# A change to a kernel

A Trainium2 kernel in raw Bass. Each change is traced through the code before it is run; then its result is given, and at the end why.

## The inputs

From the reference program:

~~~python
kernel_name = 'mk_seq_preln_d2_jaxref_r8_2a11ef'
~~~

The reference program's inputs, by name, type and shape:

~~~text
L0_attn_x: float32 [1, 1024, 256]
L0_attn_Wq: float32 [256, 256]
L0_attn_bq: float32 [256]
L0_attn_Wk: float32 [256, 256]
L0_attn_bk: float32 [256]
L0_attn_Wv: float32 [256, 256]
L0_attn_bv: float32 [256]
L0_attn_Wo: float32 [256, 256]
L0_attn_bo: float32 [256]
L0_ffn_wq_gate: int32 [704, 256]
L0_ffn_s_gate: float32 [704]
L0_ffn_wq_up: int32 [704, 256]
L0_ffn_s_up: float32 [704]
L0_ffn_wq_down: int32 [256, 704]
L0_ffn_s_down: float32 [256]
L1_attn_Wq: float32 [256, 256]
L1_attn_Wk: float32 [256, 256]
L1_attn_Wv: float32 [256, 256]
L1_attn_Wo: float32 [256, 256]
L1_ffn_gate_w: float32 [256, 768]
L1_ffn_up_w: float32 [256, 768]
L1_ffn_down_w: float32 [768, 256]
L1_ffn_gate_scale: float32 [768]
L1_ffn_up_scale: float32 [768]
L1_ffn_down_scale: float32 [256]
~~~

## The kernel

This version passes the check below. Parts that the changes do not touch are left out, as marked.

~~~python
from contextlib import ExitStack
import numpy as np
import concourse.bass as bass
from concourse import mybir
P = 128
T, C = 1024, 256
NH, HD = 16, 16
HID0, HID1 = 704, 768
NT = T // P
CH = 512
NC = T // CH
CJ = C // P
G = 4
NG = NH // G
TPC = CH // P
LAYERS = 2
HT = 6
NEG = -3.0e38
EPS = 1e-5
ZERO_POINT = 128.0
SCALE = float(HD) ** -0.5
F32, BF16, FP16, I32 = mybir.dt.float32, mybir.dt.bfloat16, mybir.dt.float16, mybir.dt.int32
ALU = mybir.AluOpType
ACT = mybir.ActivationFunctionType
AX_X = mybir.AxisListType.X
Q_PARTS = (0, 0, 0, 1, 1, 2)
K_PARTS = (0, 1, 2, 0, 1, 0)
QK_ROWS = len(Q_PARTS) * HD
ALIBI_ROWS = (3, 0)
MAX_ROWS = 2
K_MAX = [QK_ROWS + a for a in ALIBI_ROWS]
K_EXP = [k + MAX_ROWS for k in K_MAX]
def hid_rows(layer, ht):
    return min(P, (HID0, HID1)[layer] - ht * P)
def ring_a_jobs():
    jobs = []
    for L in range(LAYERS):
        jobs += [("xnT", L, t) for t in range(NT)]
        if L == 0:
            jobs += [("w1T", m) for m in range(4)]
            jobs += [(w, k) for w in ("gateT", "upT", "downT") for k in range(HT // 2)]
        jobs += [("onT", L, t) for t in range(NT)]
        if L == 0:
            jobs += [("ffnT", L, t) for t in range(NT)]
        jobs += [("gate", L, c, ht) for c in range(NC) for ht in range(HT)]
    return jobs
def ring_b_jobs():
    jobs = []
    for L in range(LAYERS):
# ... lines 50 to 61 left out
A_AT = {job: n for n, job in enumerate(ring_a_jobs())}
B_AT = {job: n for n, job in enumerate(ring_b_jobs())}
def max_items(c):
    items = []
    if c > 0:
        items += [(qt, 0, (h,), 0, CH * c) for qt in range(TPC) for h in range(G)]
    for qt in reversed(range(TPC)):
        keys = P * (qt + 1)
        per = CH // keys
        items += [(qt, 1, tuple(range(h, h + per)), CH * c, keys) for h in range(0, G, per)]
    return items
T_LAG = 3
LEAD = 22
RATIO = 3.6
def attention_order():
    entries = []
    waiting = []
    for cg in range(NC * NG):
        for n, it in enumerate(max_items(cg // NG)):
            entries.append(("max", cg, it))
            if waiting and n == T_LAG:
                entries.append(("turn", waiting.pop()))
        waiting.append(cg)
    entries.append(("turn", waiting.pop()))
    order, done = [], 0
    def upto(n):
        nonlocal done
        while done < min(n, len(entries)):
            order.append(entries[done])
            done += 1
    steps = exp_steps()
    turned = {e[1]: n + 1 for n, e in enumerate(entries) if e[0] == "turn"}
    for s, (cg, kt) in enumerate(steps):
        upto(max(int(LEAD + RATIO * s), turned[cg] + (3 if kt == 0 else 0)))
        order.append(("exp", s))
        if s >= 1:
            order.append(("pv", s - 1))
    upto(len(entries))
    order.append(("pv", len(steps) - 1))
    return order
def exp_steps():
    return [(cg, kt) for cg in range(NC * NG) for kt in range(TPC * (cg // NG + 1))]
STEPS = exp_steps()
ORDER = attention_order()
N_MAX = sum(e[0] in ("max", "turn") for e in ORDER)
LAST_STEP = {cg: max(s for s, x in enumerate(STEPS) if x[0] == cg) for cg in range(NC * NG)}
def step_span(s):
    cg, kt = STEPS[s]
    c, g = cg // NG, cg % NG
    return g, c, kt, max(kt * P - c * CH, 0), kt * P >= c * CH
def alibi_tail():
    bf16 = mybir.dt.np(BF16)
    start = 2.0 ** -0.5
    slopes = np.array([start * start ** i for i in range(NH)], np.float32)
    bias = slopes[:, None] * (np.arange(T, dtype=np.float32) - np.float32(T - 1))[None, :]
    rest = bias.astype(np.float32) / np.float32(SCALE)
    rows = []
    for _ in range(3):
        part = rest.astype(bf16)
        rows.append(part)
        rest = rest - part.astype(np.float32)
    rows += [np.ones((NH, T), bf16)] * MAX_ROWS
    return np.stack(rows)
def two_layer_kernel(nc, a, out, tail):
    with ExitStack() as ctx:
        def sb(name, shape, dt):
            return ctx.enter_context(nc.sbuf_tensor(name, shape, dt))
        def sem(name):
            return ctx.enter_context(nc.semaphore(name))
        ps = ctx.enter_context(nc.psum_tensor("ps", [P, 8, CH], F32))
# ... lines 132 to 137 left out
        qS = sb("qS", [P, NH, T], BF16)
        kS = sb("kS", [P, NH, T], BF16)
        v1 = sb("v1", [P, NT, NH, 2 * HD], F32)
        prob = sb("prob", [P, 3, G, CH], F32)
        oT = sb("oT", [P, NG, T], F32)
# ... lines 143 to 154 left out
        bo = sb("bo", [P, C], F32)
        flat = prob[:, :, :, :].rearrange("p r g q -> p (r g q)")
        g0 = flat[:, 0:2 * HT * C].rearrange("p (m k i) -> p m k i", m=2, k=HT)
        d0 = flat[:, 2 * HT * C:2 * HT * C + CJ * HID0].rearrange("p (j i) -> p j i", j=CJ)
        s0 = sb("s0", [P, 2, HT], F32)
        sd0 = sb("sd0", [P, CJ], F32)
        gu0T = sb("gu0T", [P, 2, CJ, HID0], F32)
        d0T = sb("d0T", [P, HT, C], F32)
        w8 = gu0T[:, :, :, :].rearrange("p m j i -> p (m j i)")[:, 0:CJ * HID1]
        w8m = d0T[:, :, :].rearrange("p k i -> p (k i)")
        gu1 = sb("gu1", [P, 2, CJ, HID1], FP16)
        d1 = w0[:, :, :, :].rearrange("p m j i -> p (m j i)")[:, 0:HT * C].rearrange("p (k i) -> p k i", k=HT)
        s1 = sb("s1", [P, 2, HT], F32)
        sd1 = sb("sd1", [P, C], F32)
        stats = sb("stats", [P, NT, 6], F32)
        mv = sb("mv", [P, NT, 2], F32)
        ve = sb("ve", [P, NT], F32)
        rstd = sb("rstd", [P, NT], F32)
        nhalf = sb("nhalf", [P, NT], F32)
        ident = sb("ident", [P, P], F32)
        identb = sb("identb", [P, P], BF16)
        mask_q = sb("mask_q", [P, P], BF16)
        mask_k = sb("mask_k", [P, P], BF16)
        fT = qS[:, :, :].rearrange("p h t -> p (h t)").bitcast(F32)[:, 0:HT * T].rearrange(
            "p (k t) -> p k t", k=HT)
        sg = rest
        qk_dram = [nc.dram_tensor(f"qk_scratch{L}", [2, 3, C, T], BF16, kind="Internal").ap() for L in range(LAYERS)]
        m_dram = nc.dram_tensor("m_scratch", [LAYERS, NC * NG, 2 * G * TPC, P], BF16, kind="Internal").ap()
        x_in = [sem(f"x_in{h}") for h in range(2)]
        w0_in = sem("w0_in")
        b0_in = sem("b0_in")
        w1_in = sem("w1_in")
        ffn0_in = sem("ffn0_in")
        ffn1s_in = sem("ffn1s_in")
        w8_in = sem("w8_in")
        tail_in = sem("tail_in")
        a_full, a_free = sem("a_full"), sem("a_free")
        b_full, b_free = sem("b_full"), sem("b_free")
        s_full, s_free = sem("s_full"), sem("s_free")
        m_full, m_free = sem("m_full"), sem("m_free")
        pv_done, o_taken = sem("pv_done"), sem("o_taken")
        consts, consts_step = sem("consts"), sem("consts_step")
        stats_done, rstd_done, xn_done = sem("stats_done"), sem("rstd_done"), sem("xn_done")
        rstd_step = sem("rstd_step")
        dve_step = sem("dve_step")
        hi_done, mid_done, lo_done = sem("hi_done"), sem("mid_done"), sem("lo_done")
        saved = [sem(f"saved{k}") for k in range(4)]
        stacked = [sem(f"stacked{mt}") for mt in range(CJ)]
        mneg_done, mT_done, m_saved, m_stacked = sem("mneg_done"), sem("mT_done"), sem("m_saved"), sem("m_stacked")
        ones_k = sem("ones_k")
        ffn0_w, ffn0_d = sem("ffn0_w"), sem("ffn0_d")
        w8_exp, w8_round, w8_step = sem("w8_exp"), sem("w8_round"), sem("w8_step")
# ... lines 207 to 212 left out
        block = ctx.enter_context(nc.Block())
        N_QK = CJ * 2 * NC
        N_STEP = len(STEPS)
        def attn_w(L, m):
            return w0[:, m] if L == 0 else w1T[:, m]
        @block.sync
        def _(sp):
            xin = a["L0_attn_x"].rearrange("o (t p) c -> p (o t) c", p=P)
            for h in range(2):
                sp.dma_start(x[:, 4 * h:4 * h + 4, :], xin[:, 4 * h:4 * h + 4, :]).then_inc(x_in[h], 16)
            sp.dma_start(kS[QK_ROWS:K_EXP[0], :, :], tail).then_inc(tail_in, 16)
            for m, n in enumerate(("Wq", "Wk", "Wv", "Wo")):
                sp.dma_start(w1r[:, m], a[f"L1_attn_{n}"].rearrange("(j p) i -> p j i", p=P)).then_inc(w1_in, 16)
            full = HID0 // P
            for m, n in enumerate(("gate", "up")):
                w = a[f"L0_ffn_wq_{n}"]
                sp.dma_start(g0[:, m, 0:full].bitcast(I32), w[0:full * P].rearrange("(k p) i -> p k i", p=P)).then_inc(ffn0_in, 16)
                sp.dma_start(g0[0:HID0 - full * P, m, full].bitcast(I32), w[full * P:HID0]).then_inc(ffn0_in, 16)
            sp.dma_start(d0[:, :, :].bitcast(I32), a["L0_ffn_wq_down"].rearrange("(j p) i -> p j i", p=P)).then_inc(ffn0_in, 16)
            for L in range(LAYERS):
                for mt in range(CJ):
                    for n in range(4):
# ... lines 235 to 237 left out
                        dst = qk_dram[L][w, :, mt * P:(mt + 1) * P, c * CH:(c + 1) * CH].rearrange("s p t -> p s t")
                        sp.dma_start(dst, parts[:, n]).then_inc(saved[n], 16)
                    for n in range(4):
                        sp.wait_ge(saved[n], 16 * (L * CJ + mt + 1))
# ... lines 242 to 246 left out
                for cg in range(NC * NG):
# ... lines 248 to 254 left out
                    if n:
                        sp.wait_ge(m_stacked, 16 * n)
                    sp.dma_start(dst, src).then_inc(m_stacked, 16)
            yout = out.rearrange("o (t p) c -> p (o t) c", p=P)
            for t in range(NT):
# ... lines 260 to 263 left out
        def _(pool):
            k = [0]
            def chain(ins):
                ins.then_inc(consts_step, 1)
                k[0] += 1
                pool.wait_ge(consts_step, k[0])
            nc.gpsimd.memset(nhalf[:], -0.5)
            nc.gpsimd.memset(ident[:], 0.0)
            nc.gpsimd.memset(identb[:], 0.0)
            nc.gpsimd.memset(mask_q[:], 0.0)
            chain(nc.gpsimd.memset(mask_k[:], 0.0))
            for m in (ident, identb):
                nc.gpsimd.affine_select(out=m[:], in_=m[:], compare_op=ALU.not_equal, fill=1.0, base=0,
                                        pattern=[[-1, P]], channel_multiplier=1)
            nc.gpsimd.affine_select(out=mask_q[:], in_=mask_q[:], compare_op=ALU.is_ge, fill=NEG, base=0,
                                    pattern=[[-1, P]], channel_multiplier=1)
            nc.gpsimd.affine_select(out=mask_k[:], in_=mask_k[:], compare_op=ALU.is_ge, fill=NEG, base=0,
                                    pattern=[[1, P]], channel_multiplier=-1).then_inc(consts, 1)
            def rstd_of(n):
                half = slice(4 * (n % 2), 4 * (n % 2) + 4)
                pool.wait_ge(stats_done, n + 1)
                nc.gpsimd.tensor_scalar(ve[:, half], mv[:, half, 1], EPS, None, ALU.add).then_inc(rstd_step, 1)
                pool.wait_ge(rstd_step, n + 1)
                nc.gpsimd.tensor_tensor(rstd[:, half], ve[:, half], nhalf[:, half], ALU.pow).then_inc(rstd_done, 1)
            rstd_of(0)
            rstd_of(1)
            pool.wait_ge(rstd_done, 2)
            chain(nc.gpsimd.memset(qS[QK_ROWS:QK_ROWS + ALIBI_ROWS[0], :, :], 1.0))
            nc.gpsimd.memset(v1[:, :, :, HD:2 * HD], 1.0).then_inc(consts, 1)
            pool.wait_ge(ffn0_in, 16 * 10)
            for m in range(2):
                for ht in range(HT):
                    r = hid_rows(0, ht)
                    w = g0[0:r, m, ht]
                    if m * HT + ht and (r < P or ht == 0):
                        pool.wait_ge(ffn0_w, m * HT + ht)
                    nc.gpsimd.tensor_scalar(w, w.bitcast(I32), -ZERO_POINT, s0[0:r, m, ht:ht + 1], ALU.add, ALU.mult).then_inc(ffn0_w, 1)
            pool.wait_ge(ffn0_w, 2 * HT)
            for j in range(CJ):
                nc.gpsimd.tensor_scalar(d0[:, j], d0[:, j].bitcast(I32), -ZERO_POINT, sd0[:, j:j + 1], ALU.add, ALU.mult).then_inc(ffn0_w, 1)
            pool.wait_ge(xn_done, NT)
            pool.wait_ge(b0_in, 16 * 4)
            for t in range(NT):
                nc.gpsimd.tensor_tensor(x[:, t], x[:, t], bo[:], ALU.add).then_inc(x_biased, 1)
            rstd_of(2)
            rstd_of(3)
            pool.wait_ge(b_full, B_AT["on", 0, 0] + 1)
            pool.wait_ge(rstd_done, 4)
            nc.gpsimd.memset(kS[K_MAX[1]:K_EXP[1], :, :], 1.0).then_inc(ones_k, 1)
            pool.wait_ge(ones_k, 1)
            rstd_of(4)
            rstd_of(5)
            pool.wait_ge(ffn1s_in, 16 * 3)
            w8_src = [a["L1_ffn_gate_w"].rearrange("(j p) i -> p j i", p=P),
                      a["L1_ffn_up_w"].rearrange("(j p) i -> p j i", p=P),
                      a["L1_ffn_down_w"].rearrange("(k p) i -> p k i", p=P)]
            for n in range(3):
                if n:
                    pool.wait_ge(w8_round, n)
                pool.dma_start(w8.rearrange("p (j i) -> p j i", j=w8_src[n].shape[1]), w8_src[n]).then_inc(w8_in, 16)
                pool.wait_ge(w8_exp, n + 1)
                chain(nc.gpsimd.tensor_scalar(w8m[:], w8m[:], 2.0 ** -6, 1.5 * 2.0 ** 20, ALU.max, ALU.mult))
                chain(nc.gpsimd.tensor_tensor(w8, w8, w8m[:], ALU.add))
                chain(nc.gpsimd.tensor_tensor(w8, w8, w8m[:], ALU.subtract))
                chain(nc.gpsimd.tensor_scalar(w8m[:], w8, 0.55 * 2.0 ** 120, 0.0, ALU.mult, ALU.mult))
                if n < 2:
                    dst = gu1[:, n].rearrange("p j i -> p (j i)")
                    nc.gpsimd.tensor_tensor(dst, w8, w8m[:], ALU.add).then_inc(w8_round, 1)
                else:
                    dst = d1[:, :, :].rearrange("p k i -> p (k i)")
                    chain(nc.gpsimd.tensor_tensor(dst, w8, w8m[:], ALU.add))
                    for ht in range(HT):
                        ins = nc.gpsimd.tensor_tensor(d1[:, ht], d1[:, ht], sd1[:], ALU.mult)
                    ins.then_inc(w8_round, 1)
            rstd_of(6)
            rstd_of(7)
        @block.tensor
        def _(pe):
            def take_a(job):
                n = A_AT[job]
                if n >= 4:
                    pe.wait_ge(a_free, n - 3)
                return ps[:, n % 4]
            def take_b(job):
                n = B_AT[job]
                if n >= 4:
                    pe.wait_ge(b_free, n - 3)
                return ps[:, 4 + n % 4]
            def ln_transposes(job, ln, L, take, full):
                for t in range(NT):
                    bank = take((job, L, t))
                    pe.wait_ge(xn_done, ln * NT + t + 1)
                    for j in range(CJ):
                        mmi = nc.tensor.transpose(bank[:, j * P:(j + 1) * P], xn[:, t, j * P:(j + 1) * P], ident[:])
                    mmi.then_inc(full, 1)
# ... lines 359 to 386 left out
            def max_scores(L, n, cg, item):
                c, g = cg // NG, cg % NG
                qt, part, heads, key0, keys = item
                bank = ps[:, 4 + n % 2]
                q0 = c * CH + qt * P
                for i, h in enumerate(heads):
                    span = bank[:, i * keys:(i + 1) * keys]
                    mmi = nc.tensor.matmul(span, qS[0:K_MAX[L], g * G + h, q0:q0 + P],
                                           kS[0:K_MAX[L], g * G + h, key0:key0 + keys], start=True, stop=part == 0)
                    if part == 1:
                        mmi = nc.tensor.matmul(span[:, keys - P:keys], identb[:], mask_q[:], start=False, stop=True)
                mmi.then_inc(m_full, 1)
            def exp_scores(L, s):
                g, c, kt, off, diagonal = step_span(s)
                q0 = c * CH
                for pair in range(G // 2):
                    n = 2 * (L * N_STEP + s) + pair
                    if n >= 2:
                        pe.wait_ge(s_free, n - 1)
                    for i in range(2):
                        h = g * G + 2 * pair + i
                        bank = ps[:, 2 * (n % 2) + i]
                        mmi = nc.tensor.matmul(bank[:, off:CH], kS[0:K_EXP[L], h, kt * P:(kt + 1) * P],
                                               qS[0:K_EXP[L], h, q0 + off:q0 + CH], start=True, stop=not diagonal)
                        if diagonal:
                            mmi = nc.tensor.matmul(bank[:, off:off + P], identb[:], mask_k[:], start=False, stop=True)
                    mmi.then_inc(s_full, 1)
            def times_v(L, s):
                g, c, kt, off, _ = step_span(s)
                cg = STEPS[s][0]
                n = L * N_STEP + s
                pe.wait_ge(s_free, 2 * (n + 1))
                if kt == 0 and L * NC * NG + cg >= 2:
                    pe.wait_ge(o_taken, L * NC * NG + cg - 1)
                bank = ps[:, 6 + cg % 2]
                for h in range(G):
                    mmi = nc.tensor.matmul(bank[32 * h:32 * h + 32, off:CH], v1[:, kt, g * G + h, :],
                                           prob[:, n % 3, h, off:CH], start=kt == 0, stop=s == LAST_STEP[cg])
                mmi.then_inc(pv_done, 1)
            def attention(L):
                m_n = L * N_MAX
                pe.wait_ge(a_free, A_AT["onT", L, 0])
                pe.wait_ge(b_free, B_AT["on", L, 0])
                loaded = set()
                for entry in ORDER:
                    if entry[0] == "max":
                        _, cg, item = entry
                        mt = cg % NG // 2
                        if mt not in loaded:
                            pe.wait_ge(stacked[mt], 16 * 12 * (L + 1))
                            loaded.add(mt)
                        if m_n >= 2:
                            pe.wait_ge(m_free, m_n - 1)
                        max_scores(L, m_n, cg, item)
                        m_n += 1
                    elif entry[0] == "turn":
                        cg = entry[1]
                        pe.wait_ge(m_free, m_n - 1)
                        pe.wait_ge(mneg_done, L * NC * NG + cg + 1)
                        nc.tensor.transpose(ps[0:2 * G * TPC, 4 + m_n % 2, 0:P // 2].bitcast(BF16),
                                            mneg[:, cg % 2].rearrange("p s h t -> p (s h t)"), identb[:]).then_inc(m_full, 1)
                        m_n += 1
                    elif entry[0] == "exp":
                        cg, kt = STEPS[entry[1]]
                        if kt == 0:
                            pe.wait_ge(m_stacked, 16 * (L * NC * NG + cg + 1))
                        exp_scores(L, entry[1])
                    else:
                        times_v(L, entry[1])
            def out_projection(L):
                pe.wait_ge(m_free, (L + 1) * N_MAX)
                pe.wait_ge(o_taken, (L + 1) * NC * NG)
                pe.wait_ge(s_free, 2 * (L + 1) * N_STEP)
                for t in range(NT + 2):
                    if t < NT:
                        bank = take_b(("on", L, t))
                        for g in range(NG):
                            mmi = nc.tensor.transpose(bank[:, g * P:(g + 1) * P], oT[:, g, t * P:(t + 1) * P], ident[:])
                        mmi.then_inc(b_full, 1)
                    if 1 <= t <= NT:
                        bank = take_a(("onT", L, t - 1))
                        pe.wait_ge(b_free, B_AT["on", L, t - 1] + 1)
                        for j in range(CJ):
                            mmi = nc.tensor.transpose(bank[:, j * P:(j + 1) * P], xn[:, t - 1, j * P:(j + 1) * P], ident[:])
                        mmi.then_inc(a_full, 1)
                    if t >= 2:
                        bank = take_b(("wo", L, t - 2))
                        pe.wait_ge(a_free, A_AT["onT", L, t - 2] + 1)
                        for j in range(CJ):
                            mmi = nc.tensor.matmul(bank[:, 0:C], onT[:, t % 2, j], attn_w(L, 3)[:, j, :], start=j == 0, stop=j == CJ - 1)
                        mmi.then_inc(b_full, 1)
            def ffn(L):
                for c in range(NC):
                    for ht in range(HT):
                        r = hid_rows(L, ht)
                        for m, (name, take, full) in enumerate((("gate", take_a, a_full), ("up", take_b, b_full))):
# ... lines 483 to 485 left out
                            if L == 1 and ht == 0:
                                pe.wait_ge(b_free, B_AT["ffnT", L, (c + 1) * TPC - 1] + 1)
                            if L == 0:
                                for j in range(CJ):
# ... lines 490 to 498 left out
                for t in range(NT):
                    bank = take_b(("down", L, t))
                    pe.wait_ge(f_done, (L * NC + t // TPC + 1) * HT)
                    if L == 1 and t == 0:
                        pe.wait_ge(w8_round, 3)
                    for ht in range(HT):
                        r = hid_rows(L, ht)
                        w = d0T if L == 0 else d1
                        mmi = nc.tensor.matmul(bank[:, 0:C], fT[0:r, ht, t * P:(t + 1) * P], w[0:r, ht, :],
                                               start=ht == 0, stop=ht == HT - 1)
                    mmi.then_inc(b_full, 1)
            pe.wait_ge(consts, 1)
            for L in range(LAYERS):
                ln_transposes("xnT", 2 * L, L, take_a, a_full)
                if L == 0:
                    pe.wait_ge(w0_in, 16 * 4)
                for mt in range(CJ):
                    for w in range(2):
                        for c in range(NC):
                            bank = take_b(("qk", L, mt, w, c))
                            pe.wait_ge(a_free, A_AT["xnT", L, (c + 1) * TPC - 1] + 1)
                            for j in range(CJ):
                                mmi = nc.tensor.matmul(bank[:, :], attn_w(L, w)[:, j, mt * P:(mt + 1) * P],
                                                       xnT[:, j, c * CH:(c + 1) * CH], start=j == 0, stop=j == CJ - 1)
                            mmi.then_inc(b_full, 1)
                if L == 0:
                    pe.wait_ge(consts, 2)
                for t in range(NT):
                    bank = take_b(("v", L, t))
                    for j in range(CJ):
                        mmi = nc.tensor.matmul(bank[:, 0:C], xnT[:, j, t * P:(t + 1) * P], attn_w(L, 2)[:, j, :],
                                               start=j == 0, stop=j == CJ - 1)
                    mmi.then_inc(b_full, 1)
                if L == 0:
                    weight_transposes()
# ... lines 534 to 539 left out
                if L == 1:
                    pe.wait_ge(w8_round, 2)
                ffn(L)
        @block.scalar
        def _(act):
# ... lines 545 to 558 left out
            def bank_a(job):
                n = A_AT[job]
                act.wait_ge(a_full, n + 1)
                return ps[:, n % 4]
            def drain_transposed(job, L):
                for t in range(NT):
                    bank = bank_a((job, L, t))
                    nc.scalar.copy(xnT[:, :, t * P:(t + 1) * P], bank[:, 0:C].rearrange("p (j t) -> p j t", j=CJ)).then_inc(a_free, 1)
            def qk_parts(L):
                for n in range(N_QK + 1):
                    if n < N_QK:
                        mt, w, c = n // 4, n // 2 % 2, n % 2
                        job = B_AT["qk", L, mt, w, c]
                        act.wait_ge(b_full, job + 1)
                        if L * N_QK + n >= 4:
                            act.wait_ge(saved[n % 4], 16 * (L * CJ + mt))
                        bias = bqk[:, w, mt:mt + 1] if L == 0 else 0.0
                        nc.scalar.activation(parts[:, n % 4, 0], ps[:, 4 + job % 4], ACT.Identity, bias=bias).then_inc(hi_done, 1)
                    if n >= 1:
                        m = n - 1
                        act.wait_ge(b_free, B_AT["qk", L, m // 4, m // 2 % 2, m % 2] + 1)
                        nc.scalar.copy(parts[:, m % 4, 1], rest[:, m % 2]).then_inc(mid_done, 1)
            for L in range(LAYERS):
# ... lines 582 to 585 left out
                if L == 0:
# ... lines 587 to 595 left out
                    for k in range(HT // 2):
                        bank = bank_a(("downT", k))
                        r = hid_rows(0, 2 * k + 1)
                        if r == P:
                            nc.scalar.copy(d0T[:, 2 * k:2 * k + 2].rearrange("p k o -> p (k o)"), bank).then_inc(a_free, 1)
                        else:
                            nc.scalar.copy(d0T[:, 2 * k], bank[:, 0:C])
                            nc.scalar.copy(d0T[0:r, 2 * k + 1], bank[0:r, C:2 * C]).then_inc(a_free, 1)
                for s in range(N_STEP):
                    off = step_span(s)[3]
# ... lines 606 to 608 left out
                    for pair in range(G // 2):
                        m = 2 * n + pair
                        act.wait_ge(s_full, m + 1)
                        nc.scalar.activation(prob[:, n % 3, 2 * pair:2 * pair + 2, off:CH],
                                             ps[:, 2 * (m % 2):2 * (m % 2) + 2, off:CH], ACT.Exp, scale=SCALE).then_inc(s_free, 1)
                for t in range(NT):
                    bank = bank_a(("onT", L, t))
                    if t >= 2:
                        act.wait_ge(b_full, B_AT["wo", L, t - 2] + 1)
                    nc.scalar.copy(onT[:, t % 2].rearrange("p j q -> p (j q)"), bank[:, 0:C]).then_inc(a_free, 1)
                if L == 0:
                    drain_transposed("ffnT", L)
                else:
                    for t in range(NT):
                        job = B_AT["ffnT", L, t]
                        act.wait_ge(b_full, job + 1)
                        nc.scalar.copy(xhl[:, :, 0, t * P:(t + 1) * P],
                                       ps[:, 4 + job % 4, 0:C].rearrange("p (j t) -> p j t", j=CJ)).then_inc(fx_hi, 1)
                    act.wait_ge(ffn1s_in, 16 * 3)
                for c in range(NC):
# ... lines 629 to 637 left out
        def _(dve):
            k = [0]
            def chain(ins):
                ins.then_inc(dve_step, 1)
                k[0] += 1
            def settle():
                dve.wait_ge(dve_step, k[0])
            def bank_b(job):
                n = B_AT[job]
                dve.wait_ge(b_full, n + 1)
                return ps[:, 4 + n % 4]
            def ln_stats(t):
                chain(nc.vector.bn_stats(stats[:, t], x[:, t]))
                settle()
                ins = nc.vector.bn_aggr(mv[:, t], stats[:, t])
                if t % 4 == 3:
                    ins.then_inc(stats_done, 1)
            def ln_normalise(ln):
                for half in range(2):
                    dve.wait_ge(rstd_done, 2 * ln + half + 1)
                    dve.wait_ge(stats_done, 2 * ln + half + 1)
                    for t in range(4 * half, 4 * half + 4):
                        nc.vector.tensor_scalar(xn[:, t], x[:, t], mv[:, t, 0:1], rstd[:, t:t + 1],
                                                ALU.subtract, ALU.mult).then_inc(xn_done, 1)
            def round_w8(n):
                dve.wait_ge(w8_in, 16 * (n + 1))
                if n:
                    dve.wait_ge(w8_round, n)
                nc.vector.tensor_scalar(w8m[:].bitcast(I32), w8.bitcast(I32), 0x7F800000, None, ALU.bitwise_and).then_inc(w8_exp, 1)
            def add_to_x(job, L, t, last=False):
                bank = bank_b((job, L, t))
                ins = nc.vector.tensor_tensor(x[:, t], bank[:, 0:C], x[:, t], ALU.add)
                return ins
            def attention(L):
                m_n = L * N_MAX
                left = {}
                for entry in ORDER:
                    if entry[0] == "max":
                        _, cg, (qt, part, heads, key0, keys) = entry
                        slot = cg % 2
                        dve.wait_ge(m_full, m_n + 1)
                        src = ps[:, 4 + m_n % 2, 0:len(heads) * keys].rearrange("p (h k) -> p h k", h=len(heads))
                        ins = nc.vector.tensor_reduce(mx[:, slot, qt, heads[0]:heads[-1] + 1, part], src, AX_X, ALU.max)
                        ins.then_inc(m_free, 1)
                        m_n += 1
                        left[cg] = left.get(cg, len(max_items(cg // NG))) - 1
                        if left[cg] == 0:
                            negate_max(L, cg, m_n)
                    elif entry[0] == "turn":
                        n = L * NC * NG + entry[1]
                        dve.wait_ge(m_full, m_n + 1)
                        if n >= 2:
                            dve.wait_ge(m_saved, 16 * (n - 1))
                        nc.vector.tensor_copy(mT[:, entry[1] % 2], ps[0:2 * G * TPC, 4 + m_n % 2, 0:P // 2].bitcast(BF16)).then_inc(mT_done, 1)
                        dve.wait_ge(mT_done, n + 1)
                        nc.vector.engine_nop().then_inc(m_free, 1)
                        m_n += 1
                        if L == 1 and entry[1] in (3, 4):
                            round_w8(entry[1] - 2)
                    elif entry[0] == "pv" and entry[1] == LAST_STEP[STEPS[entry[1]][0]]:
                        cg = STEPS[entry[1]][0]
                        dve.wait_ge(pv_done, L * N_STEP + entry[1] + 1)
                        c, g = cg // NG, cg % NG
                        nc.vector.tensor_copy(oT[:, g, c * CH:(c + 1) * CH], ps[:, 6 + cg % 2]).then_inc(o_taken, 1)
            def negate_max(L, cg, m_n):
                slot = cg % 2
# ... lines 704 to 713 left out
                nc.vector.scalar_tensor_tensor(mneg[:, slot, 1], top, -1.0, mneg[:, slot, 0],
                                               ALU.mult, ALU.subtract).then_inc(mneg_done, 1)
            for h in range(2):
                dve.wait_ge(x_in[h], 16)
                for t in range(4 * h, 4 * h + 4):
                    ln_stats(t)
            for L in range(LAYERS):
# ... lines 721 to 723 left out
                for n in range(N_QK + 1):
                    if n < N_QK:
# ... lines 726 to 731 left out
                        nc.vector.scalar_tensor_tensor(rest[:, n % 2], bank, bias, parts[:, n % 4, 0],
                                                       ALU.add, ALU.subtract).then_inc(b_free, 1)
                    if n >= 1:
                        m = n - 1
                        dve.wait_ge(mid_done, L * N_QK + m + 1)
                        nc.vector.tensor_tensor(parts[:, m % 4, 2], rest[:, m % 2], parts[:, m % 4, 1], ALU.subtract).then_inc(lo_done, 1)
                for t in range(NT):
                    bank = bank_b(("v", L, t))[:, 0:C].rearrange("p (h d) -> p h d", h=NH)
                    if L == 0:
                        ins = nc.vector.tensor_tensor(v1[:, t, :, 0:HD], bank, bv[:].rearrange("p (h d) -> p h d", h=NH), ALU.add)
                    else:
                        ins = nc.vector.tensor_copy(v1[:, t, :, 0:HD], bank)
                    ins.then_inc(b_free, 1)
                if L == 1:
                    round_w8(0)
                attention(L)
                if L == 0:
                    dve.wait_ge(x_biased, NT)
                for t in range(NT + 2):
                    if t < NT:
                        bank = bank_b(("on", L, t)).rearrange("p (h d) -> p h d", h=NH)
                        chain(nc.vector.reciprocal(rec[:, t % 2].unsqueeze(2), bank[:, :, HD:HD + 1]))
                        settle()
                        nc.vector.tensor_tensor(xn[:, t].rearrange("p (h d) -> p h d", h=NH), bank[:, :, 0:HD],
                                                rec[:, t % 2].unsqueeze(2).to_broadcast([P, NH, HD]), ALU.mult).then_inc(b_free, 1)
                    if t >= 2:
                        add_to_x("wo", L, t - 2).then_inc(b_free, 1)
                        dve.wait_ge(b_free, B_AT["wo", L, t - 2] + 1)
                        ln_stats(t - 2)
                ln_normalise(2 * L + 1)
                if L == 1:
                    for t in range(NT):
                        bank = bank_b(("ffnT", L, t))[:, 0:C].rearrange("p (j t) -> p j t", j=CJ)
                        dve.wait_ge(fx_hi, t + 1)
                        nc.vector.tensor_tensor(xhl[:, :, 1, t * P:(t + 1) * P], bank, xhl[:, :, 0, t * P:(t + 1) * P],
                                                ALU.subtract).then_inc(b_free, 1)
                for c in range(NC):
                    for ht in range(HT):
                        r = hid_rows(L, ht)
                        n = (L * NC + c) * HT + ht
                        bank = bank_b(("up", L, c, ht))
                        dve.wait_ge(a_free, A_AT["gate", L, c, ht] + 1)
                        f = fT[0:r, ht, c * CH:(c + 1) * CH]
                        if L == 0:
                            ins = nc.vector.tensor_tensor(f, bank[0:r], sg[0:r, n % 2], ALU.mult)
                        else:
                            ins = nc.vector.scalar_tensor_tensor(f, bank[0:r], s1[:, 1, ht:ht + 1], sg[:, n % 2], ALU.mult, ALU.mult)
                        ins.then_inc(f_done, 1)
                        dve.wait_ge(f_done, n + 1)
                        nc.vector.engine_nop().then_inc(b_free, 1)
                for t in range(NT):
                    ins = add_to_x("down", L, t)
                    if L == 0:
                        ins.then_inc(b_free, 1)
                        dve.wait_ge(b_free, B_AT["down", L, t] + 1)
                        ln_stats(t)
                    else:
                        ins.then_inc(x_final, 1)
                        if t < NT - 4:
                            dve.wait_ge(x_final, t + 1)
                            nc.vector.engine_nop().then_inc(b_free, 1)
_INS = ["L0_attn_x", "L0_attn_Wq", "L0_attn_bq", "L0_attn_Wk", "L0_attn_bk", "L0_attn_Wv", "L0_attn_bv", "L0_attn_Wo",
        "L0_attn_bo", "L0_ffn_wq_gate", "L0_ffn_s_gate", "L0_ffn_wq_up", "L0_ffn_s_up", "L0_ffn_wq_down",
        "L0_ffn_s_down", "L1_attn_Wq", "L1_attn_Wk", "L1_attn_Wv", "L1_attn_Wo", "L1_ffn_gate_w", "L1_ffn_up_w",
        "L1_ffn_down_w", "L1_ffn_gate_scale", "L1_ffn_up_scale", "L1_ffn_down_scale"]
def kernel(**inputs):
# ... lines 798 to 801 left out
    for name in _INS:
        arr = np.ascontiguousarray(inputs[name])
        arrays[f"in_{name}"] = arr
        aps[name] = nc.dram_tensor(f"in_{name}", arr.shape, mybir.dt.from_np(arr.dtype), kind="ExternalInput").ap()
    arrays["alibi_tail"] = alibi_tail()
    tail = nc.dram_tensor("alibi_tail", arrays["alibi_tail"].shape, BF16, kind="ExternalInput").ap()
    out = nc.dram_tensor("out", (1, T, C), F32, kind="ExternalOutput").ap()
# ... lines 809 to 812 left out
~~~

## The check

Each version is built for the chip and then run in the instruction-level simulator with its race detector on. The run must end, and the outputs must be finite and agree with the reference within bounds. A version can fail by a data race, a semaphore race, a deadlock, NaN or inf, wrong values, a read of memory that it has not written, or a refusal by the build. The simulator fills memory that was never written with NaN and refuses most reads of bytes that still belong to an earlier tile. The race detector takes semaphore waits and drains, with what follows from them, as order. Queue order serves between TensorE's matmuls and transposes, except in the row-tile case below; on another engine it does not order a compute instruction's write after an earlier compute instruction's read, whatever the distance. It also counts as data races, when nothing orders them, two engines on one PSUM bank and 32-partition quadrant, reads included; two matmuls from different row tiles of one tiling mode into one bank and quadrant; and two Pool instructions in which different Q7 cores both read or both write the same 16 partitions, the cores being counted from each operand's start partition. A wait on an engine's compute instruction covers its earlier compute instructions. Most reads of SBUF or PSUM bytes last written under another tensor's name are refused, padding included.

## Change 1, to the kernel above

~~~diff
--- before.py
+++ after.py
@@ -71,8 +71,10 @@
         items += [(qt, 1, tuple(range(h, h + per)), CH * c, keys) for h in range(0, G, per)]
     return items
 T_LAG = 3
-LEAD = 22
-RATIO = 3.6
+LEAD = 19
+TURN_AHEAD = 5
+PV_LAG = 1
+RATIO = 4.4
 def attention_order():
     entries = []
     waiting = []
@@ -89,15 +91,23 @@
         while done < min(n, len(entries)):
             order.append(entries[done])
             done += 1
-    steps = exp_steps()
     turned = {e[1]: n + 1 for n, e in enumerate(entries) if e[0] == "turn"}
-    for s, (cg, kt) in enumerate(steps):
-        upto(max(int(LEAD + RATIO * s), turned[cg] + (3 if kt == 0 else 0)))
-        order.append(("exp", s))
-        if s >= 1:
-            order.append(("pv", s - 1))
+    width = 0.0
+    for s, (cg, kt) in enumerate(exp_steps()):
+        wide = (CH - max(kt * P - cg // NG * CH, 0)) / CH
+        if kt == 0:
+            upto(turned[cg] + TURN_AHEAD)
+        upto(int(LEAD + RATIO * width))
+        order.append(("exp", s, 0))
+        upto(int(LEAD + RATIO * (width + 0.25 * wide)))
+        order.append(("exp", s, 1))
+        upto(int(LEAD + RATIO * (width + 0.5 * wide)))
+        if s >= PV_LAG:
+            order.append(("pv", s - PV_LAG))
+        width += wide
     upto(len(entries))
-    order.append(("pv", len(steps) - 1))
+    for s in range(len(exp_steps()) - PV_LAG, len(exp_steps())):
+        order.append(("pv", s))
     return order
 def exp_steps():
     return [(cg, kt) for cg in range(NC * NG) for kt in range(TPC * (cg // NG + 1))]
@@ -109,6 +119,7 @@
     cg, kt = STEPS[s]
     c, g = cg // NG, cg % NG
     return g, c, kt, max(kt * P - c * CH, 0), kt * P >= c * CH
+DIAGONAL = [s for s in range(len(STEPS)) if step_span(s)[4]]
 def alibi_tail():
     bf16 = mybir.dt.np(BF16)
     start = 2.0 ** -0.5
@@ -160,8 +171,8 @@
         sd0 = sb("sd0", [P, CJ], F32)
         gu0T = sb("gu0T", [P, 2, CJ, HID0], F32)
         d0T = sb("d0T", [P, HT, C], F32)
-        w8 = gu0T[:, :, :, :].rearrange("p m j i -> p (m j i)")[:, 0:CJ * HID1]
-        w8m = d0T[:, :, :].rearrange("p k i -> p (k i)")
+        w8 = oT[:, :, :].rearrange("p g t -> p (g t)")[:, 0:CJ * HID1]
+        w8m = oT[:, :, :].rearrange("p g t -> p (g t)")[:, CJ * HID1:2 * CJ * HID1]
         gu1 = sb("gu1", [P, 2, CJ, HID1], FP16)
         d1 = w0[:, :, :, :].rearrange("p m j i -> p (m j i)")[:, 0:HT * C].rearrange("p (k i) -> p k i", k=HT)
         s1 = sb("s1", [P, 2, HT], F32)
@@ -174,7 +185,6 @@
         ident = sb("ident", [P, P], F32)
         identb = sb("identb", [P, P], BF16)
         mask_q = sb("mask_q", [P, P], BF16)
-        mask_k = sb("mask_k", [P, P], BF16)
         fT = qS[:, :, :].rearrange("p h t -> p (h t)").bitcast(F32)[:, 0:HT * T].rearrange(
             "p (k t) -> p k t", k=HT)
         sg = rest
@@ -192,6 +202,7 @@
         b_full, b_free = sem("b_full"), sem("b_free")
         s_full, s_free = sem("s_full"), sem("s_free")
         m_full, m_free = sem("m_full"), sem("m_free")
+        masked = sem("masked")
         pv_done, o_taken = sem("pv_done"), sem("o_taken")
         consts, consts_step = sem("consts"), sem("consts_step")
         stats_done, rstd_done, xn_done = sem("stats_done"), sem("rstd_done"), sem("xn_done")
@@ -270,15 +281,19 @@
             nc.gpsimd.memset(nhalf[:], -0.5)
             nc.gpsimd.memset(ident[:], 0.0)
             nc.gpsimd.memset(identb[:], 0.0)
-            nc.gpsimd.memset(mask_q[:], 0.0)
-            chain(nc.gpsimd.memset(mask_k[:], 0.0))
+            chain(nc.gpsimd.memset(mask_q[:], 0.0))
             for m in (ident, identb):
                 nc.gpsimd.affine_select(out=m[:], in_=m[:], compare_op=ALU.not_equal, fill=1.0, base=0,
                                         pattern=[[-1, P]], channel_multiplier=1)
             nc.gpsimd.affine_select(out=mask_q[:], in_=mask_q[:], compare_op=ALU.is_ge, fill=NEG, base=0,
-                                    pattern=[[-1, P]], channel_multiplier=1)
-            nc.gpsimd.affine_select(out=mask_k[:], in_=mask_k[:], compare_op=ALU.is_ge, fill=NEG, base=0,
-                                    pattern=[[1, P]], channel_multiplier=-1).then_inc(consts, 1)
+                                    pattern=[[-1, P]], channel_multiplier=1).then_inc(consts, 1)
+            def mask_probabilities(L, steps):
+                for s in steps:
+                    off = step_span(s)[3]
+                    pool.wait_ge(s_free, 2 * (L * N_STEP + s + 1))
+                    block = prob[:, (L * N_STEP + s) % 3, :, off:off + P]
+                    nc.gpsimd.affine_select(out=block, in_=block, compare_op=ALU.is_ge, fill=0.0, base=0,
+                                            pattern=[[0, G], [1, P]], channel_multiplier=-1).then_inc(masked, 1)
             def rstd_of(n):
                 half = slice(4 * (n % 2), 4 * (n % 2) + 4)
                 pool.wait_ge(stats_done, n + 1)
@@ -305,15 +320,15 @@
             pool.wait_ge(b0_in, 16 * 4)
             for t in range(NT):
                 nc.gpsimd.tensor_tensor(x[:, t], x[:, t], bo[:], ALU.add).then_inc(x_biased, 1)
+            mask_probabilities(0, DIAGONAL)
             rstd_of(2)
             rstd_of(3)
             pool.wait_ge(b_full, B_AT["on", 0, 0] + 1)
             pool.wait_ge(rstd_done, 4)
             nc.gpsimd.memset(kS[K_MAX[1]:K_EXP[1], :, :], 1.0).then_inc(ones_k, 1)
             pool.wait_ge(ones_k, 1)
-            rstd_of(4)
-            rstd_of(5)
             pool.wait_ge(ffn1s_in, 16 * 3)
+            pool.wait_ge(b_full, B_AT["wo", 0, NT - 1] + 1)
             w8_src = [a["L1_ffn_gate_w"].rearrange("(j p) i -> p j i", p=P),
                       a["L1_ffn_up_w"].rearrange("(j p) i -> p j i", p=P),
                       a["L1_ffn_down_w"].rearrange("(k p) i -> p k i", p=P)]
@@ -322,19 +337,22 @@
                     pool.wait_ge(w8_round, n)
                 pool.dma_start(w8.rearrange("p (j i) -> p j i", j=w8_src[n].shape[1]), w8_src[n]).then_inc(w8_in, 16)
                 pool.wait_ge(w8_exp, n + 1)
-                chain(nc.gpsimd.tensor_scalar(w8m[:], w8m[:], 2.0 ** -6, 1.5 * 2.0 ** 20, ALU.max, ALU.mult))
-                chain(nc.gpsimd.tensor_tensor(w8, w8, w8m[:], ALU.add))
-                chain(nc.gpsimd.tensor_tensor(w8, w8, w8m[:], ALU.subtract))
-                chain(nc.gpsimd.tensor_scalar(w8m[:], w8, 0.55 * 2.0 ** 120, 0.0, ALU.mult, ALU.mult))
+                chain(nc.gpsimd.tensor_scalar(w8m, w8m, 2.0 ** -6, 1.5 * 2.0 ** 20, ALU.max, ALU.mult))
+                chain(nc.gpsimd.tensor_tensor(w8, w8, w8m, ALU.add))
+                chain(nc.gpsimd.tensor_tensor(w8, w8, w8m, ALU.subtract))
+                chain(nc.gpsimd.tensor_scalar(w8m, w8, 0.55 * 2.0 ** 120, 0.0, ALU.mult, ALU.mult))
                 if n < 2:
                     dst = gu1[:, n].rearrange("p j i -> p (j i)")
-                    nc.gpsimd.tensor_tensor(dst, w8, w8m[:], ALU.add).then_inc(w8_round, 1)
+                    nc.gpsimd.tensor_tensor(dst, w8, w8m, ALU.add).then_inc(w8_round, 1)
                 else:
                     dst = d1[:, :, :].rearrange("p k i -> p (k i)")
-                    chain(nc.gpsimd.tensor_tensor(dst, w8, w8m[:], ALU.add))
+                    chain(nc.gpsimd.tensor_tensor(dst, w8, w8m, ALU.add))
                     for ht in range(HT):
                         ins = nc.gpsimd.tensor_tensor(d1[:, ht], d1[:, ht], sd1[:], ALU.mult)
                     ins.then_inc(w8_round, 1)
+            rstd_of(4)
+            rstd_of(5)
+            mask_probabilities(1, DIAGONAL)
             rstd_of(6)
             rstd_of(7)
         @block.tensor
@@ -396,26 +414,23 @@
                     if part == 1:
                         mmi = nc.tensor.matmul(span[:, keys - P:keys], identb[:], mask_q[:], start=False, stop=True)
                 mmi.then_inc(m_full, 1)
-            def exp_scores(L, s):
+            def exp_scores(L, s, pair):
+                g, c, kt, off, _ = step_span(s)
+                n = 2 * (L * N_STEP + s) + pair
+                if n >= 2:
+                    pe.wait_ge(s_free, n - 1)
+                for i in range(2):
+                    h = g * G + 2 * pair + i
+                    mmi = nc.tensor.matmul(ps[:, 2 * (n % 2) + i, off:CH], kS[0:K_EXP[L], h, kt * P:(kt + 1) * P],
+                                           qS[0:K_EXP[L], h, c * CH + off:(c + 1) * CH], start=True, stop=True)
+                mmi.then_inc(s_full, 1)
+            def times_v(L, s):
                 g, c, kt, off, diagonal = step_span(s)
-                q0 = c * CH
-                for pair in range(G // 2):
-                    n = 2 * (L * N_STEP + s) + pair
-                    if n >= 2:
-                        pe.wait_ge(s_free, n - 1)
-                    for i in range(2):
-                        h = g * G + 2 * pair + i
-                        bank = ps[:, 2 * (n % 2) + i]
-                        mmi = nc.tensor.matmul(bank[:, off:CH], kS[0:K_EXP[L], h, kt * P:(kt + 1) * P],
-                                               qS[0:K_EXP[L], h, q0 + off:q0 + CH], start=True, stop=not diagonal)
-                        if diagonal:
-                            mmi = nc.tensor.matmul(bank[:, off:off + P], identb[:], mask_k[:], start=False, stop=True)
-                    mmi.then_inc(s_full, 1)
-            def times_v(L, s):
-                g, c, kt, off, _ = step_span(s)
                 cg = STEPS[s][0]
                 n = L * N_STEP + s
                 pe.wait_ge(s_free, 2 * (n + 1))
+                if diagonal:
+                    pe.wait_ge(masked, DIAGONAL.index(s) + 1 + L * len(DIAGONAL))
                 if kt == 0 and L * NC * NG + cg >= 2:
                     pe.wait_ge(o_taken, L * NC * NG + cg - 1)
                 bank = ps[:, 6 + cg % 2]
@@ -448,9 +463,9 @@
                         m_n += 1
                     elif entry[0] == "exp":
                         cg, kt = STEPS[entry[1]]
-                        if kt == 0:
+                        if kt == 0 and entry[2] == 0:
                             pe.wait_ge(m_stacked, 16 * (L * NC * NG + cg + 1))
-                        exp_scores(L, entry[1])
+                        exp_scores(L, entry[1], entry[2])
                     else:
                         times_v(L, entry[1])
             def out_projection(L):
@@ -663,7 +678,7 @@
                 dve.wait_ge(w8_in, 16 * (n + 1))
                 if n:
                     dve.wait_ge(w8_round, n)
-                nc.vector.tensor_scalar(w8m[:].bitcast(I32), w8.bitcast(I32), 0x7F800000, None, ALU.bitwise_and).then_inc(w8_exp, 1)
+                nc.vector.tensor_scalar(w8m.bitcast(I32), w8.bitcast(I32), 0x7F800000, None, ALU.bitwise_and).then_inc(w8_exp, 1)
             def add_to_x(job, L, t, last=False):
                 bank = bank_b((job, L, t))
                 ins = nc.vector.tensor_tensor(x[:, t], bank[:, 0:C], x[:, t], ALU.add)
@@ -692,8 +707,6 @@
                         dve.wait_ge(mT_done, n + 1)
                         nc.vector.engine_nop().then_inc(m_free, 1)
                         m_n += 1
-                        if L == 1 and entry[1] in (3, 4):
-                            round_w8(entry[1] - 2)
                     elif entry[0] == "pv" and entry[1] == LAST_STEP[STEPS[entry[1]][0]]:
                         cg = STEPS[entry[1]][0]
                         dve.wait_ge(pv_done, L * N_STEP + entry[1] + 1)
@@ -742,8 +755,6 @@
                     else:
                         ins = nc.vector.tensor_copy(v1[:, t, :, 0:HD], bank)
                     ins.then_inc(b_free, 1)
-                if L == 1:
-                    round_w8(0)
                 attention(L)
                 if L == 0:
                     dve.wait_ge(x_biased, NT)
@@ -766,6 +777,8 @@
                         nc.vector.tensor_tensor(xhl[:, :, 1, t * P:(t + 1) * P], bank, xhl[:, :, 0, t * P:(t + 1) * P],
                                                 ALU.subtract).then_inc(b_free, 1)
                 for c in range(NC):
+                    if L == 0:
+                        round_w8(c)
                     for ht in range(HT):
                         r = hid_rows(L, ht)
                         n = (L * NC + c) * HT + ht
@@ -779,6 +792,8 @@
                         ins.then_inc(f_done, 1)
                         dve.wait_ge(f_done, n + 1)
                         nc.vector.engine_nop().then_inc(b_free, 1)
+                if L == 0:
+                    round_w8(2)
                 for t in range(NT):
                     ins = add_to_x("down", L, t)
                     if L == 0:
~~~

### Trace

1. Hunks, in order.
 - Constants: `LEAD` 19, `RATIO` 4.4, new `TURN_AHEAD`, `PV_LAG`.
 - `attention_order`: "exp" entries become `("exp", s, pair)`. `entries` keeps its own order.
 - New `DIAGONAL`.
 - `w8` and `w8m` move from `gu0T`/`d0T` to `oT`. `mask_k` goes. Semaphore `masked` is new.
 - Pool: one memset and one affine_select removed; `mask_probabilities` added on `prob`, called for L=0 before `rstd_of(2)` and for L=1 before `rstd_of(6)`.
 - Pool waits for `wo` 0,7 before loading `w8`; `rstd_of(4)` and `rstd_of(5)` move behind the rounding.
 - PE: `exp_scores` takes a pair and loses the mask matmul; `times_v` waits on `masked`.
 - DVE: `round_w8` moves from L1 attention into the L0 FFN.

2. Does the new order keep its dependencies? For s=0, `upto(turned[0] + 5)` issues turn 0, then `upto(19)`. Next come exp (0,0) and (0,1), and pv 0 follows the exps of step 1. `upto` never goes past the list length, and every kt == 0 step first issues its own turn. The tail loop runs s = 39 only: `len(STEPS)` is 4·4+4·8 = 48, so the tail is really s = 47; the 39 is corrected. Every pv appears once. PE and DVE walk the same `ORDER`, and `N_MAX` counts only max and turn. DVE ignores "exp" whatever its length. Closed.

3. Score banks. Pair number n = 2·(48L+s)+pair uses banks 2·(n%2) and the next one. n=0 has no wait; n=2 waits `s_free` 1; n=95 waits 94. ACT increments `s_free` once per pair, so banks 0/1 are drained before reuse. `masked` also needs checking: for L=0 the first diagonal step waits 1, and for L=1 the count adds `len(DIAGONAL)` = 4·4+4·4 = 32. Pool increments once per diagonal step, in the same order. Counts agree.

4. Can Pool reach `mask_probabilities(0)` without attention's help? Before it stand `ffn0_in` 160, its own dequantisation, `xn_done` 8 and `b0_in`. None comes from attention. DVE's wait on `x_biased` is met before the masks. For L=1, `rstd_of(4)` and `rstd_of(5)` need `stats_done` 5 and 6 from DVE's L0 "down" loop, which follows `round_w8(2)`.

5. Rounding handshake by hand. Pool waits for b_full of `wo` 0,7, then issues DMA 0. DVE at c=0 waits `w8_in` 16 and raises `w8_exp` 1. Pool raises `w8_round` 1 and issues DMA 1. DVE at c=1 waits 32 and `w8_round` 1. After c=1, `round_w8(2)` waits 48 and `w8_round` 2. DVE's first wait here comes after its own waits for `b_full` of `wo` 0,7 and `rstd_done` 4, which Pool needs before DMA 0, and the later ones need from DVE only `w8_exp` counts that it has already raised, so there is no cycle.

6. Who else uses `oT` bytes? It has 4096 floats per partition; `w8` takes 0:1536 and `w8m` 1536:3072, in bounds. The L0 transposes of `oT` precede the `wo` matmuls on PE, so the Pool wait covers those reads. L1's DVE copies to `oT` come after `rstd_done` 5, an increment now behind all rounding on Pool. The wait covers the earlier Pool work. `d1` lies over `w0`; its last L0 read is `attn_w(0, 3)` in the same `wo` matmuls, covered too. All names stay `oT` and `w0`. Closed.

7. Removed `mask_k`: `consts` now rises on the `mask_q` affine_select. The waits for count 1 cover the identities before it, and the v1 memset still gives count 2. The chain wait on the `mask_q` memset covers the other memsets. No printed reader of `mask_k` remains.

8. Operands of the new affine_select. `prob` is SBUF fp32, which GpSimd may access. The view is [128, 4, 128], and the pattern `[[0, G], [1, P]]` matches. The local name `block` stays inside the function. The value is q - p >= 0, so queries at or after the key keep their value and others become 0.0. Causality is right. All Pool operands there start at partition 0, and the kS memset at partition 96 follows `rstd_done` 4, which covers the earlier masks.

9. Prob slot reuse. Pool waits `s_free` 2·(n+1), both pairs written. PE waits for `masked` before reading. ACT's own reuse wait is in omitted lines 606 to 608 and is not judged. PE's read follows the mask, so a wait on `pv_done` would carry it.

10. What does ACT now compute in the masked triangle? Before, PE added `mask_k` = -3.0e38 there ahead of Exp, giving 0. Now `ACT.Exp, scale=SCALE` runs on the raw scores, and the masking comes after. The subtracted row maximum still comes from `max_scores`, where `mask_q` removes future keys. So a future key may lie above the maximum, and the exponent may be positive.

11. How large? In layer 0, `ALIBI_ROWS[0]` = 3 rows add bias/SCALE, where bias = slope·(key-1023). Head 0 has slope 2**-0.5 = 0.70711. In a diagonal block, take query off and key row 127, a distance of 127: the bias difference is 127·0.70711 = 89.80. The fp32 limit of exp is about 88.72. Overflow happens when the key's content score is no more than 1.08 below the row's shift. At distance 126 the bias gives 89.10, and at 125 it gives 88.39.

12. Can the row maximum lower this? For token 0 the only allowed key is itself, so the shift is exactly its own score. Later blocks have nearby past keys, each costing 0.707 per position, so the maximum stays close to the self score unless content scores are wide. Wide content scores would also push some future keys up. Eight distinct diagonal blocks (kt 0 to 7) for head 0, with distances 125 to 127 in each, give many tries; at least one inf in `prob` is nearly certain. Head 1 with slope 0.5 reaches only 63.5 and stays finite.

13. Does the inf matter? affine_select replaces it with 0.0 before `times_v`, so a true select leaves the output finite. But the ACTIVATE has already written inf into `prob`, and the check counts that as inf on the way. The Trainium skill's ScalarE page says +Inf maps to +Inf for exp and that exp overflows far positive, and nothing printed in the kernel holds the value down.

14. Weighing. Order, slots, handshakes and aliasing close. The open fault is layer 0, head 0, first group: Exp of an unmasked future score near 89.8 overflows at the first diagonal step, ahead of any mask. It is expected on every schedule. The remaining doubt is whether the content scores happen to keep it under, or whether an intermediate inf that is replaced goes unnoticed. The forecast is an inf in `prob` on the way.

Verdict before the run: it produces NaN or inf (chance of passing: 22 in 100).

### Result

The version produced NaN or inf.

~~~text
NonfiniteError: dt.float32@ps_set:[[4096, 128], [1, 1024]]_acted has 12 nonfinite elements, 0.0091552734375%
~~~

## Trying a fix

Steps 10 to 13 found it: `ACT.Exp` now runs on unmasked future scores. The message's 1024 columns are two whole `ps` banks, so `off` is 0, and 12 of 128·1024 is 0.00916%. A common negative bias bounds the exponent and cancels in `rec`; Pool masking stays.

~~~diff
--- before.py
+++ after.py
@@ -186,4 +186,5 @@
         identb = sb("identb", [P, P], BF16)
         mask_q = sb("mask_q", [P, P], BF16)
+        exp_bias = sb("exp_bias", [P, 1], F32)
         fT = qS[:, :, :].rearrange("p h t -> p (h t)").bitcast(F32)[:, 0:HT * T].rearrange(
             "p (k t) -> p k t", k=HT)
@@ -280,4 +281,5 @@
                 pool.wait_ge(consts_step, k[0])
             nc.gpsimd.memset(nhalf[:], -0.5)
+            nc.gpsimd.memset(exp_bias[:], -40.0)
             nc.gpsimd.memset(ident[:], 0.0)
             nc.gpsimd.memset(identb[:], 0.0)
@@ -626,5 +628,6 @@
                         act.wait_ge(s_full, m + 1)
                         nc.scalar.activation(prob[:, n % 3, 2 * pair:2 * pair + 2, off:CH],
-                                             ps[:, 2 * (m % 2):2 * (m % 2) + 2, off:CH], ACT.Exp, scale=SCALE).then_inc(s_free, 1)
+                                             ps[:, 2 * (m % 2):2 * (m % 2) + 2, off:CH], ACT.Exp,
+                                             bias=exp_bias[:, 0:1], scale=SCALE).then_inc(s_free, 1)
                 for t in range(NT):
                     bank = bank_a(("onT", L, t))
~~~

With bias -40 the finite limit moves from 88.72 to 128.72, about 38.9 above the 89.80 of head 0. A row's largest allowed term becomes about 4e-18, well inside fp32, and numerator and denominator scale alike. The memset is ordered through `consts`, PE and `s_full`; the tile is smaller than the removed `mask_k`. Remaining risks are wider content scores, slight rounding, and a later fault in the new masking or `oT` reuse. Chance of passing: 80 in 100.

The patched version passed the check.

The run confirms that the shift clears the infinity while Pool masking stays, and that its new risks did not bite; the patched version was not run on a chip. It cures the fault for these inputs. "bounds the exponent" is false: the bias only lowers it by 40, so the room still depends on the content scores. Given up are terms far below the row maximum, which underflow about 40 sooner.

## Why change 1 failed

The deciding rule comes from the message: an activation's own output must be finite, even where a later select replaces it. Before the change, `identb[:], mask_k[:]` added -3.0e38 to the future keys ahead of Exp, which protected these lines.

On a chip the ScalarE page says exp overflows far positive, but the select replaces those entries before `times_v` gets past its wait on `masked`. The output of the failing version is likely unharmed there; not run.

The trace in hindsight. Steps 10, 11 and 13 decided it, and they hold. Recounted: 48 steps, 32 diagonal ones, n = 95 waiting for 94, 4096 floats in `oT` against 3072 used. Step 12 was a guess about content scores. Its distances 125 to 127 hold 1+2+3 = 6 entries per head and block; 12 nonfinite ones mean that at least six lay nearer or in another head, so content scores added to the bias. Step 12's claim that head 1 stays finite rests on that guess. Steps 9 and 6 touch left-out lines, the `prob` reuse wait and the L1 normalisation; the patched version passed with both as they were. The result settles step 14's doubt: an activation's intermediate inf that is later replaced does fail. The passing run showed no second fault.

To carry over. When a mask moves from before an exp to after it, bound the exponent of the masked entries against a shift that never saw them: here slope times the largest distance in the block, plus content scores, against 88.72.
